# A change to a kernel

A Trainium2 kernel in raw Bass. Each change is traced through the code before it is run; then its result is given, and at the end why.

## The inputs

From the reference program:

~~~python
kernel_name = 'mk_decoder_preln_d1_seqx_r2_8773e6'
~~~

The reference program's inputs, by name, type and shape:

~~~text
x: float32 [8, 100, 512]
ctx_1024: float32 [8, 722, 512]
mask_SxS2_ik0: int32 [100, 722]
L0_attn_Wg: float32 [512, 512]
L0_attn_bg: float32 [512]
L0_attn_Wv: float32 [512, 512]
L0_attn_bv: float32 [512]
L0_attn_Wd: float32 [512, 512]
L0_attn_bd: float32 [512]
L0_xattn_Wq: float32 [512, 512]
L0_xattn_Wk: float32 [512, 512]
L0_xattn_Wv: float32 [512, 512]
L0_ffn_w_gate: float32 [2048, 512]
L0_ffn_w_up: float32 [2048, 512]
L0_ffn_w_down: float32 [512, 2048]
~~~

## The kernel

This version passes the check below. Parts that the changes do not touch are left out, as marked.

~~~python
from contextlib import ExitStack
import concourse.bass as bass
from concourse import mybir
ALU = mybir.AluOpType
ACT = mybir.ActivationFunctionType
AX = mybir.AxisListType
F32 = mybir.dt.float32
BF16 = mybir.dt.bfloat16
I16 = mybir.dt.int16
I32 = mybir.dt.int32
U8 = mybir.dt.uint8
F32R = mybir.dt.float32r
RADD = bass.bass_isa.ReduceOp.add
P = 128
LN_EPS = 1e-5
CLIP_EPS = 1e-5
MASKED = -1e30
def decoder_layer(nc, x, ctx_rows, ctx_cols, mask, WgT, bg, WvT, bv, WdT, bd, Wq, Wk, WxvT,
                  w_gateT, w_upT, w_downT, out):
    B, S, D = x.shape
    T = ctx_rows.shape[1]
    I = w_gateT.shape[1]
    KD = D // P
    KI = I // P
    HB = B // 2
    HC = HB * S
    TT = (T + P - 1) // P
    TR = T - (TT - 1) * P
    TH = T // 2
    NC = I // 512
    QC = I * D // P // 2048
    SCALE = float(D) ** -0.5
    assert T % 2 == 0 and TH < 512 and HC <= 512
    ROW_PARTS = ((P, 0, 3), (P, 3, TT - 1), (TR, TT - 1, TT))
    ABS_AT = {1: [(0, 0), (0, 1)], 2: [(1, 0), (1, 1)], 3: [(1, 2), (1, 3)]}
    ABS_V = {1: [(0, 2), (0, 3)]}
    ABS_COUNT = [2, 6, 10]
    ROUND_AT = {2: [(0, 0), (0, 1)], 3: [(0, 2), (0, 3)], 5: [(1, 0)]}
    assert QC == 4 and KD == 4 and HB == 4
    with ExitStack() as ctx:
        def sb(name, shape, dt):
            return ctx.enter_context(nc.sbuf_tensor(name, shape, dt))
        def sem(name):
            return ctx.enter_context(nc.semaphore(name))
# ... lines 45 to 69 left out
        hm4 = col[0:S, 20:20 + NC]
        mask_raw = maskbias[0:S, :].bitcast(I32)
        QF = KD // 2
# ... lines 73 to 79 left out
            def __init__(self, start, length):
                self.start, self.end, self.here = start, start + length, start
            def at(self, name, shape, dt, over=None):
                n = size[dt]
                for k in shape[1:]:
                    n *= k
                if over is not None:
                    return nc.alloc_sbuf_tensor_at(name, shape, dt, offset=over)
                n = (n + 31) // 32 * 32
                off = self.here
                self.here += n
                assert self.here <= self.end, (name, self.here - self.end)
                return nc.alloc_sbuf_tensor_at(name, shape, dt, offset=off)
            def back(self):
                self.here = self.start
        at0 = slab
        def region(length):
            nonlocal at0
            r = Region(at0, length)
            at0 += length
            return r
# ... lines 101 to 167 left out
        tt = [r_raw.at(f"tt{i}", [P, 512], F32) for i in range(2)]
        hid = r_raw.at("hid", [P, I], F32)
# ... lines 170 to 174 left out
        ups = [r_w.at(f"ups{i}", [P, 512], F32) for i in range(2)]
        hid_last = r_w.at("hid_last", [P, I], F32)
        psS = ctx.enter_context(nc.psum_tensor("psS", [P, 2, 512], F32))
        bank = [psS[:, 0, :], psS[:, 1, :]]
        bank += [ctx.enter_context(nc.psum_tensor(f"bank{i}", [P, 512], F32))[:, :] for i in range(2, 8)]
# ... lines 180 to 261 left out
        h3T_ready = sem("h3T_ready")
        gate_mm = sem("gate_mm")
        up_mm = sem("up_mm")
        t_ready = sem("t_ready")
        pg_ready = sem("pg_ready")
        up_copied = sem("up_copied")
        hid_ready = sem("hid_ready")
        hid_ready_p = sem("hid_ready_p")
        hq_step = sem("hq_step")
        hsc_ready = sem("hsc_ready")
        hqi_ready = sem("hqi_ready")
        hqb_ready = sem("hqb_ready")
        hid_turned = sem("hid_turned")
        hidT_ready = sem("hidT_ready")
        down_mm = sem("down_mm")
        res_ready = sem("res_ready")
        passed = sem("passed")
        LN3 = 10
        HQ = NC + 4
        TW = [(0, T // 2 + T // 2 % 2), (T // 2 + T // 2 % 2, T)]
        PT_PARTS = ((0, P, 3), (3, P, TT - 4), (TT - 1, TR, 1))
        tern = [w_gate, w_up, w_down]
        over_down = w_down[:, :, :].rearrange("p a b -> p (a b)").bitcast(F32)
        def raw_chunk(m, c):
            if m == 1 and c < 2:
                return over_down[:, c * 2048:(c + 1) * 2048]
            if m == 1:
                return raw_rest[:, (c - 2) * 2048:(c - 1) * 2048]
            return raw0[:, c * 2048:(c + 1) * 2048]
        def tern_chunk(m, c):
            return tern[m][:, :, :].rearrange("p a b -> p (a b)")[:, c * 2048:(c + 1) * 2048]
        def gu_bank(f, c):
            if isinstance(f, int) and f == B - 1:
                return ((bank[0], bank[1]), (bank[2], bank[4]), (bank[3], bank[5]), (bank[0], bank[1]))[c]
            return bank[2 + c % 2], bank[4 + c % 2]
        def cols_of(e):
            return slice(e * P, (e + 1) * P)
        def as_f32(t):
            return t.bitcast(F32)
        block = ctx.enter_context(nc.Block())
        @block.sync
        def _(sp):
            def load_x(h):
                sp.dma_start(x1[0:S, h * HB:(h + 1) * HB, :],
                             x[h * HB:(h + 1) * HB].rearrange("b s d -> s b d")).then_inc(x_in[h], 16)
            load_x(0)
            for k in range(KD):
                sp.dma_start(w_q[:, k, :], Wq[cols_of(k), :]).then_inc(qk_in[k], 16)
                sp.dma_start(w_k[:, k, :], Wk[cols_of(k), :]).then_inc(qk_in[k], 16)
            for i, w in enumerate((WgT, WvT, WdT)):
                sp.dma_start(w_raw[:, i, :, :], w.rearrange("(k p) e -> p k e", p=P)).then_inc(sru_w_in[i], 16)
            load_x(1)
            for j, bb in enumerate((bg, bv, bd)):
                sp.dma_start(bias[:, j, :], bb).then_inc(bias_in, 16)
            wT = [w.rearrange("(k p) o -> p k o", p=P) for w in (w_gateT, w_upT, w_downT)]
# ... lines 317 to 324 left out
            def of_batch(t, b, what):
                return t[b] if isinstance(b, int) else t[bass.ds(b, 1), :, :].rearrange(f"o {what} -> (o {what.split()[0]}) {what.split()[1]}")
            def load_ctx_cols(b, hf):
                t0, t1 = TW[hf]
                sp.dma_start(ctxT_raw[:, :, t0:t1],
                             of_batch(ctx_cols, b, "d t")[:, t0:t1].rearrange("(k p) t -> p k t", p=P)).then_inc(ctxT_in[hf], 16)
            def load_ctx_rows(b, par):
                full = (TT - 1) * P
                src = of_batch(ctx_rows, b, "t d")
                sp.dma_start(ctx_raw[par][:, 0:TT - 1, :], src[0:full, :].rearrange("(k p) d -> p k d", p=P)).then_inc(ctx_in[par], 16)
                sp.dma_start(ctx_raw[par][0:TR, TT - 1, :], src[full:T, :]).then_inc(ctx_in[par], 16)
            def store(f, par):
                sp.wait_ge(res_ready, f + 1)
                sp.dma_start(of_batch(out, f, "s d"), res[par][0:S, :]).then_inc(stored[par], 16)
# ... lines 339 to 344 left out
            def next_cols(b, hf):
                sp.wait_ge(s_mm[hf], b)
                load_ctx_cols(b, hf)
            def next_rows(b, par):
                sp.wait_ge(pv_mm, b - 1)
                load_ctx_rows(b, par)
# ... lines 351 to 374 left out
        def _(pool):
            pool.memset(ident[:, :], 0.0).then_inc(id_zero, 1)
            pool.memset(ident_b[:, :], 0.0).then_inc(id_zero, 1)
            pool.memset(minus_half[:, :], -0.5).then_inc(id_zero, 1)
            pool.memset(eps[:, :], LN_EPS).then_inc(id_zero, 1)
            pool.wait_ge(id_zero, 4)
            for m in (ident, ident_b):
                pool.affine_select(out=m[:, :], in_=m[:, :], compare_op=ALU.not_equal, fill=1.0, base=0,
                                   pattern=[[-1, P]], channel_multiplier=1).then_inc(consts, 1)
            def ln_rstd(n, h):
                b0 = h * HB
                pool.wait_ge(mv_ready, (n + 1) * HB)
                pool.tensor_scalar(veps[0:S, b0:b0 + HB], mv[0:S, b0:b0 + HB, 1], LN_EPS, None, ALU.add).then_inc(ve_ready, 1)
                pool.wait_ge(ve_ready, n + 1)
                pool.tensor_tensor(rstd[0:S, b0:b0 + HB], veps[0:S, b0:b0 + HB], minus_half[0:S, 0:HB],
                                   ALU.pow).then_inc(rstd_ready, 1)
            def weight_total(m):
                pool.wait_ge(wtot_ready, m + 1)
                pool.partition_all_reduce(wall[:, m:m + 1], wtot[:, m:m + 1], P, RADD).then_inc(wall_ready, 1)
            def weights_lo(e):
                for i in range(3):
                    pool.wait_ge(w_hi_ready, 3 * e + i + 1)
                    pool.tensor_tensor(w_lo[:, i, :, cols_of(e)], w_raw[:, i, :, cols_of(e)], as_f32(w_hi[:, i, :, cols_of(e)]),
                                       ALU.subtract).then_inc(w_ready_p, 1)
            def cols_lo(b, hf):
                t0, t1 = TW[hf]
                pool.wait_ge(ctxT_hi_ready[hf], b + 1)
                pool.tensor_tensor(ctxT_lo[:, :, t0:t1], ctxT_raw[:, :, t0:t1], as_f32(ctxT_hi[:, :, t0:t1]),
                                   ALU.subtract).then_inc(ctxT_ready[hf], 1)
            def rows_lo(b, par, parts=(0, 1, 2)):
                for n in parts:
                    r, j0, j1 = ROW_PARTS[n]
                    pool.wait_ge(ctx_hi_ready, 3 * b + n + 1)
                    pool.tensor_tensor(ctx_lo[par][0:r, j0:j1, :], ctx_raw[par][0:r, j0:j1, :], as_f32(ctx_hi[0:r, j0:j1, :]),
                                       ALU.subtract).then_inc(ctx_ready, 1)
            def ln3_rstd(f):
                pool.wait_ge(mv3_ready, f + 1)
                pool.tensor_tensor(veps[0:S, 0:1], mv[0:S, 0, 1:2], eps[0:S, :], ALU.add).then_inc(ve3_ready, 1)
                pool.wait_ge(ve3_ready, f + 1)
                pool.tensor_tensor(rstd[0:S, 0:1], veps[0:S, 0:1], minus_half[0:S, 0:1], ALU.pow).then_inc(rstd3_ready, 1)
            ln_rstd(0, 0)
            weights_lo(1)
# ... lines 417 to 427 left out
            cols_lo(1, 1)
            rows_lo(1, 1)
            ln3_rstd(0)
            cols_lo(2, 0)
            cols_lo(2, 1)
            cols_lo(3, 0)
            def both(b, par):
                ln3_rstd(b - 1)
                rows_lo(b, par)
                cols_lo(b + 1, 1)
                cols_lo(b + 2, 0)
            with pool.Fori(1, HB - 1) as j:
                for u in range(2):
                    both(j * 2 + u, u)
            ln3_rstd(B - 3)
            rows_lo(B - 2, 0)
            cols_lo(B - 1, 1)
            rows_lo(B - 1, 1, (0,))
            ln3_rstd(B - 2)
            rows_lo(B - 1, 1, (1, 2))
            ln3_rstd(B - 1)
            for c in range(NC - 1):
                pool.wait_ge(pg_ready, NC * (B - 1) + c + 1)
                pool.wait_ge(up_copied, c + 1)
                hc = hid_last[0:S, c * 512:(c + 1) * 512]
                pool.tensor_tensor(hc, hc, ups[c % 2][0:S, :], ALU.mult).then_inc(hid_ready_p, 1)
        @block.tensor
        def _(pe):
            pe.wait_ge(consts, 2)
            def mm3(dst, w_hi, w_lo, x_hi, x_lo, start, stop):
                pe.matmul(dst, w_lo, x_hi, start=start, stop=False)
                pe.matmul(dst, w_hi, x_lo, start=False, stop=False)
                return pe.matmul(dst, w_hi, x_hi, start=False, stop=stop)
            def turn_rows(n):
                bk = bank[6 + n % 2]
                pe.wait_ge(h_ready, n + 1)
                for k in range(KD):
                    t = pe.transpose(bk[:, k * S:(k + 1) * S], hst[n % 2][0:S, cols_of(k)], ident[0:S, 0:S])
                t.then_inc(h_turned, 1)
            def m_product(k):
                pe.wait_ge(*((qk_in[k], 32) if k == 0 else (qk_ready, 2 * k)))
                for t in range(KD):
                    if k == 0:
                        mm = pe.matmul(bank[t][:, 0:D], w_q[:, k, cols_of(t)], w_k[:, k, :], start=True, stop=False)
                    else:
                        mm = mm3(bank[t][:, 0:D], qk_hi[:, k - 1, 0, cols_of(t)], w_q_lo[:, k, cols_of(t)],
                                 qk_hi[:, k - 1, 1, :], w_k_lo[:, k, :], False, k == KD - 1)
                    if k == KD - 1:
                        mm.then_inc(m_mm, 1)
            def sru(j, i0=0, i1=3, k0=0, k1=KD):
                h, e = divmod(j, KD)
                for i in range(i0, i1):
                    if k0 > 0:
                        pass
                    elif h == 0 and e == 0:
                        pe.wait_ge(w_ready, i + 1)
                    elif h == 0:
# ... lines 485 to 507 left out
            def q_rows(h, t0, t1):
                if t0 == 0:
                    pe.wait_ge(hT_ready, B + (h + 1) * HB)
                for t in range(t0, t1):
                    if h == 0:
                        pe.wait_ge(tanh_ready, 3 * (2 * KD - 2) + t + 1)
                    elif t == 0:
                        pe.wait_ge(q_ready, KD)
                    for k in range(KD):
                        mm = mm3(bank[2 * h + t][:, 0:HC], M_hi[:, k, cols_of(t)], M_lo[:, k, cols_of(t)],
                                 hT_hi[h][:, k, :], hT_lo[h][:, k, :], k == 0, k == KD - 1)
                    mm.then_inc(q_mm, 1)
# ... lines 520 to 565 left out
            def scores(b, par, hf, k0=0, k1=KD, first=False):
                if k0 == 0:
                    pe.wait_ge(ctxT_ready[hf], b + 1)
                if first and hf == 0:
                    pe.wait_ge(*((qs_first_ready, 1) if k0 == 0 else (qs_ready, 1)))
                elif k0 == 0 and hf == 0:
                    pe.wait_ge(qs_ready, b + 1)
# ... lines 573 to 580 left out
            def turn_p(b):
                pe.wait_ge(p_ready, b + 1)
                for j in range(TT):
                    n = P if j < TT - 1 else TR
                    t = pe.transpose(psS[0:n, j // 3, (j % 3) * S:(j % 3 + 1) * S], pr[0:S, j * P:j * P + n], ident[0:S, 0:S])
                t.then_inc(p_turned, 1)
            def pv(b, par, first=False, parts=(0, 1, 2)):
                if 0 in parts:
                    pe.wait_ge(PT_ready, 3 * b + 3)
                if 0 in parts and not first:
                    pe.wait_ge(x2_ready, b)
                for n in parts:
# ... lines 593 to 599 left out
            def turn_y(b):
                pe.wait_ge(ys_ready, b + 1)
                for k in range(KD):
                    t = pe.transpose(psT[:, k * S:(k + 1) * S], ys[0:S, cols_of(k)], ident[0:S, 0:S])
                t.then_inc(y_turned, 1)
            def xv(b):
                pe.wait_ge(yT_ready, b + 1)
                for k in range(KD):
                    mm = mm3(psY[0:S, :], yT_hi[:, k, :], yT_lo[:, k, :], wx_hi[:, k, :], wx_lo[:, k, :], k == 0, k == KD - 1)
                mm.then_inc(xv_mm, 1)
            def turn_q3(f, prev):
                pe.wait_ge(q3_ready, f + 1)
                if prev:
                    pe.wait_ge(hidT_ready, 2 * f)
                for k in range(KD):
                    t = pe.transpose(psTb[:, k * S:(k + 1) * S], q3b[0:S, cols_of(k)], ident_b[0:S, 0:S])
                t.then_inc(q3_turned, 1)
            def gate_up(f, c, first=False):
                if first and c == 0:
                    pe.wait_ge(tern_ready, 2 * QC)
                if c == 0:
                    pe.wait_ge(h3T_ready, f + 1)
                last = isinstance(f, int) and f == B - 1
                if c >= 2 and not last:
                    pe.wait_ge(hid_ready, NC * f + c - 1)
                if c in (1, 2) and last:
                    pe.wait_ge(hid_ready, NC * f + c - 2)
                if c == NC - 1 and last:
                    pe.wait_ge(pg_ready, NC * f + 1)
                    pe.wait_ge(up_copied, 1)
                for n, (w, done) in enumerate(((w_gate, gate_mm), (w_up, up_mm))):
                    if c == 1 and n == 1 and not (first or last):
                        pe.wait_ge(res_ready, f)
                    for k in range(KD):
                        mm = pe.matmul(gu_bank(f, c)[n][0:S, :], h3T[:, k, :], w[:, k, c * 512:(c + 1) * 512],
                                       start=(k == 0), stop=(k == KD - 1))
                    mm.then_inc(done, 1)
            def turn_hid(f, half, to):
                last = isinstance(f, int) and f == B - 1
                pe.wait_ge(hqb_ready, f + 1 + (half if last else 0))
                for i in range(KI // 2):
                    n = half * KI // 2 + i
                    t = pe.transpose(to.bitcast(BF16)[:, i * S:(i + 1) * S], hq[0:S, cols_of(n)], ident_b[0:S, 0:S])
                t.then_inc(hid_turned, 1)
            def down(f, to):
                for i in range(KI):
                    if i % (KI // 2) == 0:
                        pe.wait_ge(hidT_ready, 2 * f + 1 + i // (KI // 2))
                    mm = pe.matmul(to[0:S, :], hidT[:, i, :], w_down[:, i, :], start=(i == 0), stop=(i == KI - 1))
                mm.then_inc(down_mm, 1)
            def both(b, f, par, npar):
# ... lines 651 to 712 left out
            for c in range(NC):
                gate_up(b, c)
            pe.wait_ge(pg_ready, NC * b + 2)
            turn_hid(f, 0, bank[2])
            turn_hid(f, 1, psT)
# ... lines 718 to 722 left out
        def _(act):
            def rows_hi(n):
                h, b = n // HB % 2, n % HB
                act.wait_ge(h_turned, n + 1)
                act.activation(hT_hi[h][:, :, b * S:(b + 1) * S], bank[6 + n % 2][:, 0:KD * S].rearrange("p (k s) -> p k s", k=KD),
                               ACT.Copy).then_inc(hT_hi_ready, 1)
            def m_hi(t):
                act.wait_ge(m_mm, t + 1)
                act.activation(M_hi[:, t, :], bank[t][:, 0:D], ACT.Copy).then_inc(m_hi_ready, 1)
            def qk_parts_hi(k):
                act.wait_ge(qk_in[k], 32)
                for i, w in enumerate((w_q, w_k)):
                    act.activation(qk_hi[:, k - 1, i, :], w[:, k, :], ACT.Copy).then_inc(qk_hi_ready, 1)
            def weights_hi(e, i0=0, i1=3):
                for i in range(i0, i1):
                    if e == 0:
                        act.wait_ge(sru_w_in[i], 16)
                    act.activation(w_hi[:, i, :, cols_of(e)], w_raw[:, i, :, cols_of(e)], ACT.Copy).then_inc(w_hi_ready, 1)
            def sru_tanh(j, i0=0, i1=3):
                e = j % KD
                if j == 0:
                    act.wait_ge(bias_halved, 2)
                else:
                    act.wait_ge(scan_ready, j)
                for i, (dst, s) in list(enumerate(((tg, 0.5), (tv, 1.0), (td, 0.5))))[i0:i1]:
                    act.wait_ge(sru_mm, 3 * j + i + 1)
                    act.activation(dst[:, :], bank[3 * (j % 2) + i][:, 0:HC], ACT.Tanh,
                                   bias=bias[:, i, e:e + 1], scale=s).then_inc(tanh_ready, 1)
            def weight_abs(m, c):
                if c == 0:
                    act.wait_ge(raw_in[m], 16 if m != 1 else 16 * QC)
                if m == 2 and c == 0:
                    act.wait_ge(rounded, QC + 1)
                if m == 2 and c >= 2:
                    act.wait_ge(wabs, ABS_COUNT[m] - 4 + c - 1)
                act.activation(tern_chunk(m, c % 2 if m == 2 else c), raw_chunk(m, c), ACT.Abs, accum_out=wsum[:, m, c:c + 1]).then_inc(wabs, 1)
            qk_parts_hi(1)
            qk_parts_hi(2)
# ... lines 761 to 788 left out
            def cols_hi(b, hf):
                t0, t1 = TW[hf]
                act.wait_ge(ctxT_in[hf], b * 16 + 16)
                act.activation(ctxT_hi[:, :, t0:t1], ctxT_raw[:, :, t0:t1], ACT.Copy).then_inc(ctxT_hi_ready[hf], 1)
            def ctx_rows_hi(b, par, n, parts=(0, 1, 2)):
                act.wait_ge(ctx_in[par], n * 32 + 32)
                if not (isinstance(b, int) and b == 0):
                    act.wait_ge(pv_mm, b)
                for r, j0, j1 in (ROW_PARTS[i] for i in parts):
                    act.activation(ctx_hi[0:r, j0:j1, :], ctx_raw[par][0:r, j0:j1, :], ACT.Copy).then_inc(ctx_hi_ready, 1)
            def q_copy(h, t):
                act.wait_ge(q_mm, h * KD + t + 1)
                act.activation(qT[:, t, h * HC:(h + 1) * HC], bank[2 * h + t][:, 0:HC], ACT.Copy).then_inc(q_ready, 1)
            def first_q_hi(dst, k0, k1, done):
                act.wait_ge(q_ready, k1)
                act.activation(dst, qT[:, k0:k1, 0:S], ACT.Copy).then_inc(done, 1)
            def q_hi(b, par, first=False):
                if not first:
                    act.wait_ge(s_mm[1], b - 1)
                act.activation(qs_hi[par][:, :, :], qT[:, :, bass.ds(b * S, S)], ACT.Copy).then_inc(qs_hi_ready, 1)
            def softmax(b, first=False):
                act.wait_ge(nmax_ready, b + 1)
                if not first:
                    act.wait_ge(p_turned, b)
                act.activation(pr[0:S, :], sm[0:S, :], ACT.Exp, bias=nmax, scale=SCALE, accum_out=rsum).then_inc(p_ready, 1)
            def p_hi(b, first=False):
                act.wait_ge(p_turned, b + 1)
                if not first:
                    act.wait_ge(pv_mm, b)
                for j0, n, k in PT_PARTS:
                    c0 = (j0 % 3) * S
                    act.activation(PT_hi[0:n, j0:j0 + k, :], psS[0:n, j0 // 3, c0:c0 + k * S].rearrange("p (k s) -> p k s", k=k),
                                   ACT.Copy).then_inc(PT_hi_ready, 1)
            def scale_y(b, first=False):
                act.wait_ge(pv_mm, b + 1)
                act.wait_ge(rinv_ready, b + 1)
                if not first:
                    act.wait_ge(y_turned, b)
                act.activation(ys[0:S, :], psY[0:S, :], ACT.Copy, scale=rinv).then_inc(ys_ready, 1)
            def y_hi(b, first=False):
                act.wait_ge(y_turned, b + 1)
                if not first:
                    act.wait_ge(xv_mm, b)
                act.activation(yT_hi[:, :, :], psT[:, 0:KD * S].rearrange("p (k s) -> p k s", k=KD), ACT.Copy).then_inc(yT_hi_ready, 1)
            def tanh_gate(f, c, par, first=False):
                if c == 0:
                    act.wait_ge(sg_ready, f + 1)
                act.wait_ge(gate_mm, NC * f + c + 1)
                if not (first and c < 2):
                    act.wait_ge(pg_ready, NC * f + c - 1)
                act.activation(tt[c % 2][0:S, :], gu_bank(f, c)[0][0:S, :], ACT.Tanh, scale=sg[par]).then_inc(t_ready, 1)
            def copy_up(c):
                if c == 0:
                    act.wait_ge(s_mm[1], B)
                act.wait_ge(up_mm, NC * (B - 1) + c + 1)
                if c >= 2:
                    act.wait_ge(hid_ready_p, c - 1)
                act.activation(ups[c % 2][0:S, :], gu_bank(B - 1, c)[1][0:S, :], ACT.Copy).then_inc(up_copied, 1)
            def copy_hid(f, half, at):
                act.wait_ge(hid_turned, 2 * f + half + 1)
                if half == 0 and not (isinstance(f, int) and f == 0):
                    act.wait_ge(down_mm, f)
                act.activation(hidT[:, half * KI // 2:(half + 1) * KI // 2, :],
                               at.bitcast(BF16)[:, 0:KI // 2 * S].rearrange("p (k s) -> p k s", s=S),
                               ACT.Copy).then_inc(hidT_ready, 1)
            def both(b, f, n, par, fpar, left=2):
                p_hi(b)
                copy_hid(f - 1, 1, psT)
                ctx_rows_hi(b, par, n)
                if left > 1:
                    q_hi(b + 2, par)
                cols_hi(b + 1, 1)
                for c in range(NC):
                    tanh_gate(f, c, fpar)
                if left > 1:
                    cols_hi(b + 2, 0)
                scale_y(b)
                y_hi(b)
                if left > 1:
                    copy_hid(f, 0, bank[3])
                    softmax(b + 1)
                else:
                    ctx_rows_hi(b + 1, 1, HB - 1, (0,))
                    softmax(b + 1)
# ... lines 873 to 903 left out
            act.wait_ge(xv_in, 16)
            act.activation(wx_hi[:, :, :], wx_raw[:, :, :], ACT.Copy).then_inc(wx_hi_ready, 1)
            scale_y(0, first=True)
            ctx_rows_hi(1, 1, 0, (0,))
# ... lines 908 to 913 left out
            cols_hi(2, 1)
            q_hi(3, 1)
            scale_y(1)
            tanh_gate(0, 0, 0, first=True)
            y_hi(1)
            for c in range(1, NC):
                tanh_gate(0, c, 0, first=True)
            cols_hi(3, 0)
            softmax(2)
            copy_hid(0, 0, bank[3])
            with act.Fori(1, HB - 1) as j:
                for u in range(2):
                    b = j * 2 + u
                    both(b, b - 1, j, u, 1 - u)
            both(B - 2, B - 3, HB - 1, 0, 1, left=1)
            b, f = B - 1, B - 2
            p_hi(b)
            copy_hid(f - 1, 1, psT)
            scale_y(b)
            tanh_gate(f, 0, 0)
            y_hi(b)
            for c in range(1, NC):
                tanh_gate(f, c, 0)
            for c in range(NC):
                tanh_gate(b, c, 1)
                if c < NC - 1:
                    copy_up(c)
            copy_hid(f, 0, bank[2])
            copy_hid(f, 1, psT)
            copy_hid(b, 0, bank[3])
            copy_hid(b, 1, psT)
        @block.vector
        def _(dve):
            def ln_stats(n, b):
                dve.bn_stats(stats[0:S, b, :], x1[0:S, b, :]).then_inc(st_step, 1)
                dve.wait_ge(st_step, n + 1)
                dve.bn_aggr(mv[0:S, b, :], stats[0:S, b, :]).then_inc(mv_ready, 1)
            def normalise(n):
                b = n % B
                if n >= 2:
                    dve.wait_ge(h_turned, n - 1)
                dve.tensor_scalar(hst[n % 2][0:S, :], x1[0:S, b, :], mv[0:S, b, 0:1], rstd[0:S, b:b + 1],
                                  ALU.subtract, ALU.mult).then_inc(h_ready, 1)
            def rows_lo(n):
                h, b = n // HB % 2, n % HB
                dst = slice(b * S, (b + 1) * S)
                dve.wait_ge(hT_hi_ready, n + 1)
                dve.tensor_tensor(hT_lo[h][:, :, dst], bank[6 + n % 2][:, 0:KD * S].rearrange("p (k s) -> p k s", k=KD),
                                  as_f32(hT_hi[h][:, :, dst]), ALU.subtract).then_inc(hT_ready, 1)
            def m_lo(t):
                dve.wait_ge(m_hi_ready, t + 1)
                dve.tensor_tensor(M_lo[:, t, :], bank[t][:, 0:D], as_f32(M_hi[:, t, :]), ALU.subtract).then_inc(m_ready, 1)
            def weights_lo(e, i0, i1):
                for i in range(i0, i1):
                    dve.wait_ge(w_hi_ready, 3 * e + i + 1)
                    dve.tensor_tensor(w_lo[:, i, :, cols_of(e)], w_raw[:, i, :, cols_of(e)], as_f32(w_hi[:, i, :, cols_of(e)]),
                                      ALU.subtract).then_inc(w_ready, 1)
            def sru_scan(j):
                h, e = divmod(j, KD)
                dve.wait_ge(tanh_ready, 3 * j + 3)
                dve.scalar_tensor_tensor(tg[:, :], tg[:, :], 1.0, tv[:, :], ALU.add, ALU.mult).then_inc(xs_ready, 1)
                dve.tensor_scalar(td[:, :], td[:, :], 0.499, 0.5, ALU.mult, ALU.add).then_inc(a_raw, 1)
                dve.wait_ge(a_raw, j + 1)
                dve.memset(td[:, :].rearrange("p (b s) -> p b s", s=S)[:, :, 0:1], 0.0).then_inc(a_ready, 1)
                dve.wait_ge(a_ready, j + 1)
                dve.wait_ge(xs_ready, j + 1)
                if h > 0:
                    dve.wait_ge(scan_turned, j - KD + 1)
                dve.tensor_tensor_scan(scanT[:, e, :], td[:, :], tg[:, :], 0.0, ALU.mult, ALU.add).then_inc(scan_ready, 1)
            def add_scan(j):
                h, e = divmod(j, KD)
                dve.wait_ge(scan_turned, j + 1)
                v = x1[0:S, h * HB:(h + 1) * HB, cols_of(e)]
                dve.scalar_tensor_tensor(v, bank[6 + e % 2][0:S, :].rearrange("s (b e) -> s b e", b=HB), 0.5, v,
                                         ALU.mult, ALU.add).then_inc(x1_ready, 1)
            def weight_abs(m, c):
                dve.wait_ge(raw_in[m], 16 if m != 1 else 16 * QC)
                dve.tensor_reduce(wsum[:, m, c:c + 1], raw_chunk(m, c), AX.X, ALU.add, apply_absolute_value=True).then_inc(wabs_v, 1)
            def weight_sum(m):
                dve.wait_ge(wabs, ABS_COUNT[m])
                dve.wait_ge(wabs_v, 2)
                dve.tensor_reduce(wtot[:, m:m + 1], wsum[:, m, :], AX.X, ALU.add).then_inc(wtot_ready, 1)
            def weight_scale(m):
                dve.wait_ge(wall_ready, m + 1)
                dve.tensor_scalar(wmean[:, m:m + 1], wall[:, m:m + 1], 1.0 / (I * D), CLIP_EPS, ALU.mult, ALU.max).then_inc(wstep, 1)
                dve.wait_ge(wstep, 2 * m + 1)
                dve.reciprocal(wscale[:, m:m + 1], wmean[:, m:m + 1]).then_inc(wscale_ready, 1)
                dve.wait_ge(wscale_ready, m + 1)
                dve.reciprocal(winv[:, m:m + 1], wscale[:, m:m + 1]).then_inc(wstep, 1)
            def weight_round(m, c):
                n = m * QC + c
                dve.tensor_scalar(tern_chunk(m, c).bitcast(I16), raw_chunk(m, c), wscale[:, m:m + 1], None, ALU.mult).then_inc(rounded, 1)
                dve.wait_ge(rounded, n + 1)
                dve.tensor_scalar(tern_chunk(m, c), tern_chunk(m, c).bitcast(I16), 1.0, -1.0, ALU.min, ALU.max).then_inc(tern_ready, 1)
            def qk_parts_lo(k):
                for i, (lo, w) in enumerate(((w_q_lo, w_q), (w_k_lo, w_k))):
                    dve.wait_ge(qk_hi_ready, 2 * (k - 1) + i + 1)
                    dve.tensor_tensor(lo[:, k, :], w[:, k, :], as_f32(qk_hi[:, k - 1, i, :]), ALU.subtract).then_inc(qk_ready, 1)
# ... lines 1012 to 1032 left out
            for i in (0, 2):
                dve.tensor_scalar(bias[:, i, :], bias[:, i, :], 0.5, None, ALU.mult).then_inc(bias_halved, 1)
            dve.wait_ge(x_in[1], 16)
            for b in range(HB, B):
# ... lines 1037 to 1083 left out
            def first_cols_lo(hf):
                t0, t1 = TW[hf]
                dve.wait_ge(ctxT_hi_ready[hf], 1)
                dve.tensor_tensor(ctxT_lo[:, :, t0:t1], ctxT_raw[:, :, t0:t1], as_f32(ctxT_hi[:, :, t0:t1]),
                                  ALU.subtract).then_inc(ctxT_ready[hf], 1)
            def q_lo(b, par):
                dve.wait_ge(qs_hi_ready, b + 1)
                dve.tensor_tensor(qs_lo[par][:, :, :], qT[:, :, bass.ds(b * S, S)], as_f32(qs_hi[par][:, :, :]), ALU.subtract).then_inc(qs_ready, 1)
            def first_q_lo(dst, hi, k0, k1, hi_done, done):
                dve.wait_ge(hi_done, 1)
                dve.tensor_tensor(dst, qT[:, k0:k1, 0:S], as_f32(hi), ALU.subtract).then_inc(done, 1)
            def p_lo(b):
                for n, (j0, r, k) in enumerate(PT_PARTS):
                    c0 = (j0 % 3) * S
                    dve.wait_ge(PT_hi_ready, 3 * b + (1, 3, 3)[n])
                    dve.tensor_tensor(PT_lo[0:r, j0:j0 + k, :], psS[0:r, j0 // 3, c0:c0 + k * S].rearrange("p (k s) -> p k s", k=k),
                                      as_f32(PT_hi[0:r, j0:j0 + k, :]), ALU.subtract).then_inc(PT_ready, 1)
            def y_lo(b):
                dve.wait_ge(yT_hi_ready, b + 1)
                dve.tensor_tensor(yT_lo[:, :, :], psT[:, 0:KD * S].rearrange("p (k s) -> p k s", k=KD),
                                  as_f32(yT_hi[:, :, :]), ALU.subtract).then_inc(yT_ready, 1)
            def softmax_max(b, hf, first=False):
# ... lines 1106 to 1115 left out
                if hf == 1:
                    dve.wait_ge(sm_ready, b * 2 + 2)
                    dve.tensor_scalar(nmax, smax, -SCALE, None, ALU.mult).then_inc(nmax_ready, 1)
            def softmax_inv(b, first=False):
                dve.wait_ge(p_ready, b + 1)
                if not first:
                    dve.wait_ge(ys_ready, b)
                dve.reciprocal(rinv, rsum).then_inc(rinv_ready, 1)
            def ln3_stats(f, par):
                ln3_sum(f, par)
                ln3_mean(f, par)
            def ln3_sum(f, par):
                dve.wait_ge(xv_mm, f + 1)
                dve.tensor_tensor(x2[par][0:S, :], psY[0:S, :], x1[0:S, bass.ds(f, 1), :].rearrange("s o d -> s (o d)"),
                                  ALU.add).then_inc(x2_ready, 1)
            def ln3_mean(f, par):
                n0 = LN3 * f
                dve.wait_ge(x2_ready, f + 1)
                dve.bn_stats(stats[0:S, 0, :], x2[par][0:S, :]).then_inc(ln3_step, 1)
                dve.wait_ge(ln3_step, n0 + 1)
                dve.sem_inc(passed, 1)
                dve.bn_aggr(mv[0:S, 0, :], stats[0:S, 0, :]).then_inc(mv3_ready, 1)
            def ln3_quant(f, par, first=False):
                n0 = LN3 * f
                dve.wait_ge(rstd3_ready, f + 1)
                dve.tensor_scalar(h3[0:S, :], x2[par][0:S, :], mv[0:S, 0, 0:1], rstd[0:S, 0:1],
                                  ALU.subtract, ALU.mult).then_inc(ln3_step, 1)
                dve.wait_ge(ln3_step, n0 + 2)
                dve.tensor_reduce(am, h3[0:S, :], AX.X, ALU.max, apply_absolute_value=True).then_inc(ln3_step, 1)
                dve.wait_ge(ln3_step, n0 + 3)
                dve.tensor_scalar(am, am, CLIP_EPS, None, ALU.max).then_inc(ln3_step, 1)
                dve.wait_ge(ln3_step, n0 + 4)
                dve.reciprocal(ra, am).then_inc(ln3_step, 1)
                dve.wait_ge(ln3_step, n0 + 5)
                dve.tensor_scalar(s127, ra, 127.0, None, ALU.mult).then_inc(ln3_step, 1)
                dve.wait_ge(ln3_step, n0 + 6)
                dve.tensor_scalar(q3i[0:S, :], h3[0:S, :], s127, None, ALU.mult).then_inc(ln3_step, 1)
                dve.tensor_scalar(fac, am, 1.0 / 127.0, None, ALU.mult).then_inc(ln3_step, 1)
                dve.wait_ge(ln3_step, n0 + 7)
                if not first:
                    dve.wait_ge(q3_turned, f)
                dve.tensor_scalar(q3b[0:S, :], q3i[0:S, :], 127.0, -128.0, ALU.min, ALU.max).then_inc(q3_ready, 1)
                dve.wait_ge(ln3_step, n0 + 8)
                dve.tensor_scalar(sg[par], fac, winv[0:S, 0:1], 0.5, ALU.mult, ALU.mult).then_inc(sg_ready, 1)
                dve.tensor_scalar(cf0, fac, gu_inv[0:S, 0:1], 0.5, ALU.mult, ALU.mult).then_inc(ln3_step, 1)
                dve.wait_ge(ln3_step, n0 + 9)
                dve.tensor_scalar(cf[par], cf0, fac, None, ALU.mult).then_inc(ln3_step, 1)
            def copy_q3(f, first=False):
                dve.wait_ge(q3_turned, f + 1)
                if not first:
                    dve.wait_ge(up_mm, NC * f)
                dve.tensor_copy(h3T[:, :, :], psTb[:, 0:KD * S].rearrange("p (k s) -> p k s", k=KD)).then_inc(h3T_ready, 1)
            def hidden(f, c):
                hc = hid[0:S, c * 512:(c + 1) * 512]
                dve.wait_ge(t_ready, NC * f + c + 1)
                dve.scalar_tensor_tensor(hc, tt[c % 2][0:S, :], 1.0, gu_bank(f, c)[0][0:S, :], ALU.add, ALU.mult).then_inc(pg_ready, 1)
                if c > 1:
                    hidden_max(f, c - 1)
                dve.wait_ge(pg_ready, NC * f + c + 1)
                dve.wait_ge(up_mm, NC * f + c + 1)
                dve.tensor_tensor(hc, hc, gu_bank(f, c)[1][0:S, :], ALU.mult).then_inc(hid_ready, 1)
                if c in (1, NC - 1):
                    hidden_max(f, (0, NC - 1)[c > 1])
            def hidden_max(f, c):
                dve.wait_ge(hid_ready, NC * f + c + 1)
                dve.tensor_reduce(hm4[:, c:c + 1], hid[0:S, c * 512:(c + 1) * 512], AX.X, ALU.max,
                                  apply_absolute_value=True).then_inc(hq_step, 1)
            def last_gate(c):
                dve.wait_ge(t_ready, NC * (B - 1) + c + 1)
                if c == 0:
                    dve.wait_ge(s_mm[1], B)
                dve.scalar_tensor_tensor(hid_last[0:S, c * 512:(c + 1) * 512], tt[c % 2][0:S, :], 1.0, gu_bank(B - 1, c)[0][0:S, :],
                                         ALU.add, ALU.mult).then_inc(pg_ready, 1)
            def last_max(c):
                dve.wait_ge(hid_ready_p, c + 1)
                dve.tensor_reduce(hm4[:, c:c + 1], hid_last[0:S, c * 512:(c + 1) * 512], AX.X, ALU.max,
                                  apply_absolute_value=True).then_inc(hq_step, 1)
            def hidden_scale(f, par):
                n0 = HQ * f + NC
                dve.wait_ge(hq_step, n0)
                dve.tensor_reduce(hm, hm4, AX.X, ALU.max).then_inc(hq_step, 1)
                dve.wait_ge(hq_step, n0 + 1)
                dve.wait_ge(ln3_step, LN3 * f + LN3)
                dve.tensor_scalar(ha, hm, cf[par], CLIP_EPS, ALU.mult, ALU.max).then_inc(hq_step, 1)
                dve.wait_ge(hq_step, n0 + 2)
                dve.reciprocal(hr, ha).then_inc(hq_step, 1)
                dve.wait_ge(hq_step, n0 + 3)
                dve.tensor_scalar(hsc, hr, cf[par], 127.0, ALU.mult, ALU.mult).then_inc(hsc_ready, 1)
            def round_hidden(f, par, first=False):
                hidden_scale(f, par)
                dve.wait_ge(hsc_ready, f + 1)
                if not first:
                    dve.wait_ge(hid_turned, 2 * f)
                dve.tensor_scalar(hqi[0:S, :], hid[0:S, :], hsc, None, ALU.mult).then_inc(hqi_ready, 1)
            def clip_hidden(f, par):
                dve.tensor_scalar(fo[par], ha, winv[0:S, 2:3], 1.0 / 127.0, ALU.mult, ALU.mult).then_inc(hq_step, 1)
                dve.wait_ge(hqi_ready, f + 1)
                dve.tensor_scalar(hq[0:S, :], hqi[0:S, :], 127.0, -128.0, ALU.min, ALU.max).then_inc(hqb_ready, 1)
            def quant_hidden(f, par):
                round_hidden(f, par)
                clip_hidden(f, par)
            def result(f, par, stores, at=bank[5]):
                dve.wait_ge(down_mm, f + 1)
                dve.wait_ge(hq_step, HQ * f + HQ)
                dve.wait_ge(stored[par], 16 * (stores + 1))
                dve.scalar_tensor_tensor(res[par][0:S, :], at[0:S, :], fo[par], x2[par][0:S, :], ALU.mult, ALU.add).then_inc(res_ready, 1)
            def hidden_all(f):
                for c in range(NC):
                    hidden(f, c)
            def both(b, f, par, fpar, stores, left=2):
                ln3_stats(f, fpar)
# ... lines 1227 to 1249 left out
            dve.wait_ge(mask_in, 16)
            dve.tensor_scalar(maskbias[0:S, :], mask_raw, 0.0, MASKED, ALU.is_equal, ALU.mult).then_inc(mask_ready, 1)
            rows_lo(14)
            rows_lo(15)
# ... lines 1254 to 1269 left out
            softmax_max(1, 0)
            y_lo(0)
            softmax_max(1, 1)
            weight_round(2, 3)
            dve.wait_ge(wstep, 6)
            dve.tensor_tensor(gu_inv[:, :], winv[:, 0:1], winv[:, 1:2], ALU.mult).then_inc(wstep, 1)
            dve.wait_ge(wstep, 7)
            ln3_sum(0, 0)
# ... lines 1278 to 1282 left out
            q_lo(3, 1)
            hidden(0, 0)
            y_lo(1)
            for c in range(1, NC):
                hidden(0, c)
            softmax_max(2, 0)
            round_hidden(0, 0, first=True)
            softmax_max(2, 1)
            clip_hidden(0, 0)
            with dve.Fori(1, HB - 1) as j:
                for u in range(2):
                    b = j * 2 + u
                    both(b, b - 1, u, 1 - u, j - 1)
            both(B - 2, B - 3, 0, 1, HB - 2, left=1)
            b, f = B - 1, B - 2
            ln3_stats(f, 0)
            p_lo(b)
            softmax_inv(b)
            ln3_quant(f, 0)
            result(f - 1, 1, HB - 2)
            copy_q3(f)
            hidden(f, 0)
            y_lo(b)
            ln3_stats(b, 1)
            hidden(f, 1)
            ln3_quant(b, 1)
            copy_q3(b)
            for c in range(2, NC):
                hidden(f, c)
            last_gate(0)
            quant_hidden(f, 0)
            last_gate(1)
            last_gate(2)
            last_max(0)
            last_gate(3)
            last_max(1)
            c = NC - 1
            hc = hid_last[0:S, c * 512:(c + 1) * 512]
            dve.wait_ge(pg_ready, NC * b + c + 1)
            dve.wait_ge(up_mm, NC * b + c + 1)
            dve.tensor_tensor(hc, hc, gu_bank(b, c)[1][0:S, :], ALU.mult).then_inc(hid_ready, 1)
            last_max(2)
            dve.wait_ge(hid_ready, NC * b + 1)
            dve.tensor_reduce(hm4[:, c:c + 1], hc, AX.X, ALU.max, apply_absolute_value=True).then_inc(hq_step, 1)
            hidden_scale(b, 1)
            dve.wait_ge(hsc_ready, b + 1)
            dve.wait_ge(hid_turned, 2 * b)
            for half in range(2):
                part = slice(half * I // 2, (half + 1) * I // 2)
                dve.tensor_scalar(hqi[0:S, part], hid_last[0:S, part], hsc, None, ALU.mult).then_inc(hqi_ready, 1)
                if half == 0:
                    dve.tensor_scalar(fo[1], ha, winv[0:S, 2:3], 1.0 / 127.0, ALU.mult, ALU.mult).then_inc(hq_step, 1)
                dve.wait_ge(hqi_ready, b + 1 + half)
                dve.tensor_scalar(hq[0:S, part], hqi[0:S, part], 127.0, -128.0, ALU.min, ALU.max).then_inc(hqb_ready, 1)
            result(f, 0, HB - 1, psY)
            result(b, 1, HB - 1)
def kernel(**inputs):
    import numpy as _np
    import concourse.bacc as _bacc
    from concourse import mybir as _mybir
    from concourse.bass_utils import run_bass_kernel_spmd as _run
    a = {k: _np.asarray(v) for k, v in inputs.items()}
    def turned(name):
        return a[name].T
    def column(name):
        return a[name].reshape(-1, 128).T
# ... lines 1349 to 1368 left out
    for name, v in laid.items():
        v = _np.ascontiguousarray(v)
        arrays[f"in_{name}"] = v
        args.append(nc.dram_tensor(f"in_{name}", v.shape, _mybir.dt.from_np(v.dtype), kind="ExternalInput").ap())
    out = nc.dram_tensor("out", a["x"].shape, _mybir.dt.float32, kind="ExternalOutput").ap()
# ... lines 1374 to 1377 left out
~~~

## The check

Each version is built for the chip and then run in the instruction-level simulator with its race detector on. The run must end, and the outputs must be finite and agree with the reference within bounds. A version can fail by a data race, a semaphore race, a deadlock, NaN or inf, wrong values, a read of memory that it has not written, or a refusal by the build. The simulator fills memory that was never written with NaN and refuses most reads of bytes that still belong to an earlier tile.

## Change 1, to the kernel above

~~~diff
--- before.py
+++ after.py
@@ -280,6 +280,7 @@
         HQ = NC + 4
         TW = [(0, T // 2 + T // 2 % 2), (T // 2 + T // 2 % 2, T)]
         PT_PARTS = ((0, P, 3), (3, P, TT - 4), (TT - 1, TR, 1))
+        BY_POOL = [(B - 2, 2), (B - 2, 3), (B - 1, 0), (B - 1, 1), (B - 1, 2)]
         tern = [w_gate, w_up, w_down]
         over_down = w_down[:, :, :].rearrange("p a b -> p (a b)").bitcast(F32)
         def raw_chunk(m, c):
@@ -446,11 +447,11 @@
             ln3_rstd(B - 2)
             rows_lo(B - 1, 1, (1, 2))
             ln3_rstd(B - 1)
-            for c in range(NC - 1):
-                pool.wait_ge(pg_ready, NC * (B - 1) + c + 1)
-                pool.wait_ge(up_copied, c + 1)
-                hc = hid_last[0:S, c * 512:(c + 1) * 512]
-                pool.tensor_tensor(hc, hc, ups[c % 2][0:S, :], ALU.mult).then_inc(hid_ready_p, 1)
+            for n, (f, c) in enumerate(BY_POOL):
+                pool.wait_ge(pg_ready, NC * f + c + 1)
+                pool.wait_ge(up_copied, n + 1)
+                hc = (hid_last if f == B - 1 else hid)[0:S, c * 512:(c + 1) * 512]
+                pool.tensor_tensor(hc, hc, ups[n % 2][0:S, :], ALU.mult).then_inc(hid_ready_p, 1)
         @block.tensor
         def _(pe):
             pe.wait_ge(consts, 2)
@@ -622,11 +623,9 @@
                 last = isinstance(f, int) and f == B - 1
                 if c >= 2 and not last:
                     pe.wait_ge(hid_ready, NC * f + c - 1)
-                if c in (1, 2) and last:
-                    pe.wait_ge(hid_ready, NC * f + c - 2)
-                if c == NC - 1 and last:
-                    pe.wait_ge(pg_ready, NC * f + 1)
-                    pe.wait_ge(up_copied, 1)
+                if c >= 1 and last:
+                    pe.wait_ge(pg_ready, NC * f + c - 2)
+                    pe.wait_ge(up_copied, c)
                 for n, (w, done) in enumerate(((w_gate, gate_mm), (w_up, up_mm))):
                     if c == 1 and n == 1 and not (first or last):
                         pe.wait_ge(res_ready, f)
@@ -837,13 +836,14 @@
                 if not (first and c < 2):
                     act.wait_ge(pg_ready, NC * f + c - 1)
                 act.activation(tt[c % 2][0:S, :], gu_bank(f, c)[0][0:S, :], ACT.Tanh, scale=sg[par]).then_inc(t_ready, 1)
-            def copy_up(c):
-                if c == 0:
+            def copy_up(n):
+                f, c = BY_POOL[n]
+                if n == 0:
                     act.wait_ge(s_mm[1], B)
-                act.wait_ge(up_mm, NC * (B - 1) + c + 1)
-                if c >= 2:
-                    act.wait_ge(hid_ready_p, c - 1)
-                act.activation(ups[c % 2][0:S, :], gu_bank(B - 1, c)[1][0:S, :], ACT.Copy).then_inc(up_copied, 1)
+                act.wait_ge(up_mm, NC * f + c + 1)
+                if n >= 2:
+                    act.wait_ge(hid_ready_p, n - 1)
+                act.activation(ups[n % 2][0:S, :], gu_bank(f, c)[1][0:S, :], ACT.Copy).then_inc(up_copied, 1)
             def copy_hid(f, half, at):
                 act.wait_ge(hid_turned, 2 * f + half + 1)
                 if half == 0 and not (isinstance(f, int) and f == 0):
@@ -932,12 +932,14 @@
             scale_y(b)
             tanh_gate(f, 0, 0)
             y_hi(b)
-            for c in range(1, NC):
+            tanh_gate(f, 1, 0)
+            for c in range(2, NC):
                 tanh_gate(f, c, 0)
+                copy_up(c - 2)
             for c in range(NC):
                 tanh_gate(b, c, 1)
                 if c < NC - 1:
-                    copy_up(c)
+                    copy_up(c + 2)
             copy_hid(f, 0, bank[2])
             copy_hid(f, 1, psT)
             copy_hid(b, 0, bank[3])
@@ -1180,15 +1182,16 @@
                 dve.wait_ge(hid_ready, NC * f + c + 1)
                 dve.tensor_reduce(hm4[:, c:c + 1], hid[0:S, c * 512:(c + 1) * 512], AX.X, ALU.max,
                                   apply_absolute_value=True).then_inc(hq_step, 1)
-            def last_gate(c):
-                dve.wait_ge(t_ready, NC * (B - 1) + c + 1)
-                if c == 0:
+            def last_gate(f, c):
+                dve.wait_ge(t_ready, NC * f + c + 1)
+                if f == B - 1 and c == 0:
                     dve.wait_ge(s_mm[1], B)
-                dve.scalar_tensor_tensor(hid_last[0:S, c * 512:(c + 1) * 512], tt[c % 2][0:S, :], 1.0, gu_bank(B - 1, c)[0][0:S, :],
-                                         ALU.add, ALU.mult).then_inc(pg_ready, 1)
-            def last_max(c):
-                dve.wait_ge(hid_ready_p, c + 1)
-                dve.tensor_reduce(hm4[:, c:c + 1], hid_last[0:S, c * 512:(c + 1) * 512], AX.X, ALU.max,
+                dve.scalar_tensor_tensor((hid_last if f == B - 1 else hid)[0:S, c * 512:(c + 1) * 512], tt[c % 2][0:S, :], 1.0,
+                                         gu_bank(f, c)[0][0:S, :], ALU.add, ALU.mult).then_inc(pg_ready, 1)
+            def last_max(n):
+                f, c = BY_POOL[n]
+                dve.wait_ge(hid_ready_p, n + 1)
+                dve.tensor_reduce(hm4[:, c:c + 1], (hid_last if f == B - 1 else hid)[0:S, c * 512:(c + 1) * 512], AX.X, ALU.max,
                                   apply_absolute_value=True).then_inc(hq_step, 1)
             def hidden_scale(f, par):
                 n0 = HQ * f + NC
@@ -1301,28 +1304,30 @@
             ln3_quant(f, 0)
             result(f - 1, 1, HB - 2)
             copy_q3(f)
+            y_lo(b)
             hidden(f, 0)
-            y_lo(b)
             ln3_stats(b, 1)
             hidden(f, 1)
             ln3_quant(b, 1)
             copy_q3(b)
-            for c in range(2, NC):
-                hidden(f, c)
-            last_gate(0)
+            last_gate(f, 2)
+            last_gate(f, 3)
+            last_gate(b, 0)
+            last_max(0)
+            last_max(1)
             quant_hidden(f, 0)
-            last_gate(1)
-            last_gate(2)
-            last_max(0)
-            last_gate(3)
-            last_max(1)
+            last_gate(b, 1)
+            last_gate(b, 2)
+            last_max(2)
+            last_gate(b, 3)
+            last_max(3)
             c = NC - 1
             hc = hid_last[0:S, c * 512:(c + 1) * 512]
             dve.wait_ge(pg_ready, NC * b + c + 1)
             dve.wait_ge(up_mm, NC * b + c + 1)
             dve.tensor_tensor(hc, hc, gu_bank(b, c)[1][0:S, :], ALU.mult).then_inc(hid_ready, 1)
-            last_max(2)
-            dve.wait_ge(hid_ready, NC * b + 1)
+            last_max(4)
+            dve.wait_ge(hid_ready, NC * f + 3)
             dve.tensor_reduce(hm4[:, c:c + 1], hc, AX.X, ALU.max, apply_absolute_value=True).then_inc(hq_step, 1)
             hidden_scale(b, 1)
             dve.wait_ge(hsc_ready, b + 1)
~~~

### Trace

**Step 1. The diff, hunk by hunk.**
- `BY_POOL` is added: five (f, c) pairs. With D = 512, `QC == 4` gives I = 2048, so NC = 4. With HB = 4, B = 8. The pairs are (6,2), (6,3), (7,0), (7,1), (7,2).
- Pool tail: five multiplies instead of three, on `hid` or `hid_last` with `ups[n % 2]`; waits on `pg_ready` and `up_copied`, increments `hid_ready_p`.
- PE `gate_up`: for the last f, c >= 1 waits on `pg_ready` and `up_copied`; its `hid_ready` waits go.
- ACT `copy_up(n)`: indexed by `BY_POOL`; reads an up bank, writes `ups[n % 2]`.
- ACT tail: `copy_up(0)` and `copy_up(1)` follow `tanh_gate(6,2)` and `tanh_gate(6,3)`; the last f uses `copy_up(c + 2)`.
- DVE `last_gate(f, c)` and `last_max(n)`: generalised to `hid`, `pg_ready`, `hm4`, `hq_step`.
- DVE tail: `y_lo(b)` moves ahead of `hidden(f, 0)`; `hidden(f, 2)` and `hidden(f, 3)` are replaced; the final `hid_ready` wait becomes NC * f + 3.

**Step 2. PE bank reuse in `gate_up(7, c)`.** For f = 6, `gu_bank` gives c = 2 banks (2,4) and c = 3 banks (3,5). For f = 7 it gives (0,1), (2,4), (3,5), (0,1). At c = 1 the new wait is `pg_ready` >= 28 + 1 - 2 = 27 and `up_copied` >= 1. Value 27 is `last_gate(6,2)`, the last reader of bank 2, which itself follows the tanh through `t_ready`. `up_copied` 1 is the copy out of bank 4. At c = 2 the waits are 28 and 2, covering banks 3 and 5. At c = 3 they are 29 and 3: the gate of (7,0) and `copy_up(2)` = (7,0), covering banks 0 and 1. All three reuses are closed by these two waits.

**Step 3. The `ups` slots.** ACT n = 0 writes slot 0, n = 1 slot 1. At n = 2 `act.wait_ge(hid_ready_p, n - 1)` asks for 1, which is Pool's read of slot 0 at n = 0. At n = 4 it asks for 3, Pool's n = 2. Pool waits `up_copied` >= n + 1 before each read. The slots are ordered. `ups` lives in region `r_w`, whose other tenants are partly left out; the first write still waits for `s_mm[1]` >= 8, but whether some other reader remains cannot be settled from the printed lines.

**Step 4. Pool on `hid`.** For n = 0 Pool waits `pg_ready` >= 24 + 3 = 27, the completion of `last_gate(6,2)`. For n = 1 it waits 28. The operands are SBUF float32, so the PSUM ban on this engine is respected, the PSUM data having been copied by ACT. `last_max(0)` and `last_max(1)` read `hid` after `hid_ready_p` 1 and 2. That data path is ordered.

**Step 5. The remaining `hid_ready` values.** `hidden(6,0)` brings 25 and `hidden(6,1)` brings 26. `gate_up(6,2)` waits 24 + 2 - 1 = 25 and `gate_up(6,3)` waits 26, both met. The final DVE multiply brings 27, and the new `dve.wait_ge(hid_ready, NC * f + 3)` with f = 6 asks for 27. This count agrees.

**Step 6. What went with the removed `hidden(f, 2)` and `hidden(f, 3)`.** The body of `hidden` holds more than gate and multiply:
`if c > 1: hidden_max(f, c - 1)` and
`if c in (1, NC - 1): hidden_max(f, (0, NC - 1)[c > 1])`.
By hand, the old schedule ran:
- c = 0: no max.
- c = 1: `hidden_max(f, 0)`.
- c = 2: `hidden_max(f, 1)`.
- c = 3: `hidden_max(f, 2)`, then `hidden_max(f, 3)`.

That is four maxima and four `hq_step` increments. Question: who takes the maximum of chunk 1 of f = 6 now? `hidden(f, 1)` still takes only chunk 0. `last_gate(f, 2)` and `last_gate(f, 3)` hold no max. `last_max(0)` is (6,2) and `last_max(1)` is (6,3). No line of the new tail issues `hidden_max(6, 1)`. Three increments replace four.

**Step 7. The `hq_step` count followed to the wait.** Each f adds four maxima, three in `hidden_scale` (`hm`, `ha`, `hr`) and one for `fo` in `clip_hidden`: 8, which equals `HQ = NC + 4`. For f = 0 the printed lines give exactly 8. The body of DVE `both` is left out, but the waits `HQ * f + NC` and `HQ * f + HQ` fit the same 8 per f. After f = 0..5 the value is 48. In the tail, chunk 0 gives 49, `last_max(0)` 50, `last_max(1)` 51. Then `quant_hidden(f, 0)` enters `round_hidden`, then `hidden_scale(6, 0)`, where n0 = 8 * 6 + 4 = 52 and the first line is `dve.wait_ge(hq_step, n0)`. The value is 51.

Could another engine supply the missing one? Every printed increment of `hq_step` is on a DVE instruction, and later ones, such as `last_max(2)`, sit behind this wait on the same in-order queue. The wait can never be met.

**Step 8. Does DVE reach that wait?** `last_gate(6,2)` needs `t_ready` 27, `last_gate(6,3)` 28 and `last_gate(7,0)` 29. ACT issues `tanh_gate(6,2)`, `copy_up(0)`, `tanh_gate(6,3)`, `copy_up(1)`, `tanh_gate(7,0)`. The copies need `up_mm` 27 and 28 with no `hid_ready_p` wait for n < 2. `tanh_gate(7,0)` needs `pg_ready` >= 28 + 0 - 1 = 27 and `gate_mm` 29. `gate_up(7,0)` waits only for `h3T_ready` 8, given by `copy_q3(b)` earlier on DVE. `last_max(0)` and `last_max(1)` are met by Pool per step 4. So the tail runs up to `quant_hidden(f, 0)`.

**Step 9. The moved `y_lo(b)`.** It waits `yT_hi_ready` 8, from ACT `y_hi(7)`, after `tanh_gate(6,0)`, which needs `pg_ready` >= 23 and `gate_mm` 25. Neither needs `hidden(6,0)`. Whether PE issues `turn_y(7)` before `gate_up(6,2)`, which waits on `hid_ready` 25, is in left-out lines. If it does not, this stalls too, again as a hang.

**Step 10. Who is left waiting.** DVE stands at `hq_step` 52, so `hqb_ready` never reaches 7. PE stands in `turn_hid(6, 0, bank[2])` at `pe.wait_ge(hqb_ready, f + 1 ...)`, ACT in `copy_hid(6, 0, ...)` or a later gate at the latest, and SP's store of batch 6 waits on `res_ready` 7. A stale `hm4[:, 1:2]` would have given a wrong scale, but the hang comes before that value is used.

**Step 11. Weighing.** The bank reuse, the `ups` rotation and the `hid_ready` count hold. The certain fault is the lost `hidden_max(6, 1)`: 51 increments against a wait for 52, on every schedule. A race from the earlier `ups` write is only possible and rests on unseen layout. The forecast is a run that never ends, stopping at the first wait of `hidden_scale(6, 0)`.

Verdict before the run: it deadlocks (chance of passing: 3 in 100).

### Result

The version deadlocked.

~~~text
DeadlockException: Deadlock detected!
simulate(): machine quiescent with 7 timeline(s) still parked — deadlock:
  Core 0: DVE waits for an instruction of its own.
  The program has branches, so an instruction said to be still to come may never run.
  Core 0: DVE is stuck at I-3568 (TensorReduce, kernel.py:1199): hq_step (Sem202) is 51 and must be >= 52. DVE I-3568 (TensorReduce, kernel.py:1199) would add 1, but DVE is stuck at it; 11 more instructions would add to it.
  Core 0: PE is stuck at I-1967 (EventSemaphore, just before kernel.py:641): pg_ready (Sem198) is 29 and must be >= 30. DVE I-3583 (TensorScalarPtr, kernel.py:1189) would add 1, but comes 9 instructions after I-3568, where DVE is stuck; 2 more instructions would add to it.
  Core 0: ACT is stuck at I-2549 (Activation, kernel.py:838): pg_ready (Sem198) is 29 and must be >= 30. DVE I-3583 (TensorScalarPtr, kernel.py:1189) would add 1, but comes 9 instructions after I-3568, where DVE is stuck; 2 more instructions would add to it.
  Core 0: PL is stuck at I-426 (EventSemaphore, just before kernel.py:454): pg_ready (Sem198) is 29 and must be >= 30. DVE I-3583 (TensorScalarPtr, kernel.py:1189) would add 1, but comes 9 instructions after I-3568, where DVE is stuck; 2 more instructions would add to it.
  Core 0: SP is stuck at I-243 (DMACopy, kernel.py:339): res_ready (Sem209) is 6 and must be >= 7. DVE I-3620 (TensorScalarPtr, kernel.py:1224) would add 1, but comes 30 instructions after I-3568, where DVE is stuck; 1 more instruction would add to it.
~~~

## Trying a fix

Step 7 of the trace found this fault: DVE is stuck with `hq_step` at 51 and must be >= 52, the first wait of `hidden_scale(6, 0)`. The repair has to supply `hidden_max(6, 1)`; after `last_gate(f, 2)` it takes the place that `hidden(f, 2)` gave it.

~~~diff
--- before.py
+++ after.py
@@ -1312,4 +1312,5 @@
             copy_q3(b)
             last_gate(f, 2)
+            hidden_max(f, 1)
             last_gate(f, 3)
             last_gate(b, 0)
~~~

`hidden_max(6, 1)` waits for `hid_ready` 26, which `hidden(6, 1)` gives, and fills `hm4[:, 1:2]`. `hq_step` then reaches 52, 56 after `clip_hidden`, and 60 for f = 7, as `hidden_scale` asks. The DVE tail beyond the old stop is new ground: a left-out PE line that still waits for `hid_ready` above 27 would hang. The printed waits there fit, and the earlier `ups` writes already ran without a reported race. Chance of passing: 91 in 100.

The patched version passed the check.

The run confirms that the fourth maximum of f = 6 was all the check still lacked; the patched version was not run on a chip. The patch cures the fault: the chunk's maximum is computed again, so both its value and its count return. It gives up no part of the change. The forecast's worry about a left-out PE wait on `hid_ready` above 27 was a guess, and no such wait stopped the run.

## Why change 1 failed

The rule comes from the code: where all of a semaphore's increments come from one in-order queue, as with `hq_step` on DVE, a wait on that queue for an absolute count is met only if that many increments stand before it. Before the change, `hidden(f, 2)` protected the count, since its line `if c > 1: hidden_max(f, c - 1)` issued the maximum deferred from chunk 1. A chip would hang as well (not run): the Trainium skill's page "Debugging Trainium Hangs" lists unsatisfiable semaphore waits among the usual causes.

The trace in hindsight. The forecast of a deadlock was right, and steps 6 and 7 hold.

Step 10 is false where it says "PE stands in `turn_hid(6, 0, bank[2])` at" `hqb_ready`. PE stands one wait earlier, at `pe.wait_ge(pg_ready, NC * b + 2)`, which needs 30 while the value is 29. ACT's place, left open there, is `tanh_gate(7, 3)`, which waits for `pg_ready` 28 + 3 - 1 = 30.

Step 9's doubt about the moved `y_lo(b)` rested on left-out lines; DVE got past it, and the patched version keeps the move. Step 3's doubt about `ups` in `r_w` raised no race in the passing simulator run. Step 7's 8 per batch for the loop rested partly on the left-out `both`; the reported 51 agrees.

To carry over. When calls to a helper are replaced by a narrower one, list every instruction the helper issued for each argument, including work deferred from an earlier chunk, and recount each semaphore that those instructions raise up to its next absolute wait.
